# Reordering the requantisation scale computation of the final quantised feed-forward block on the Vector engine

A Trainium2 kernel in raw Bass, reviewed for correctness before it was run.

## The reference

~~~python
import numpy as np
import jax
import jax.numpy as jnp
def _softmax(x, axis=-1):
    return jax.nn.softmax(x, axis=axis)
def _gelu(x):
    return jax.nn.gelu(x, approximate=True)
def _silu(x):
    return jax.nn.silu(x)
def _sigmoid(x):
    return jax.nn.sigmoid(x)
def _layernorm(x, axis=-1, eps=1e-05):
    m = jnp.mean(x, axis=axis, keepdims=True)
    v = jnp.var(x, axis=axis, keepdims=True)
    return (x - m) / jnp.sqrt(v + eps)
def _scatter_add(tgt, idx, src, axis=0):
    return tgt.at[idx].add(src)
def _segment_sum(src, seg, n):
    return jax.ops.segment_sum(src, seg, n)
kernel_name = 'mk_xattn_ffn_d2_seqx_r8_40024c'
def setup_inputs(seed: int=0):
    np.random.seed(seed)
    _w = jnp.asarray
    def _rec_inputs():
        import jax
        import jax.numpy as jnp
        _rk = jax.random.key(seed)
        x = -0.0002928 + 1 * jax.random.normal(jax.random.fold_in(_rk, 1), (64, 64, 128), jnp.float32)
        _lenS = 64 - jax.random.randint(jax.random.fold_in(_rk, 7), (64,), 0, max(1, 64 // 4) + 1, jnp.int32)
        _lenS2 = 64 - jax.random.randint(jax.random.fold_in(_rk, 8), (64,), 0, max(1, 64 // 4) + 1, jnp.int32)
        _ctx_512P = jax.random.normal(jax.random.fold_in(_rk, 11), (64, 16, 64), jnp.float32)
        _ctx_512c = jax.random.dirichlet(jax.random.fold_in(_rk, 511), 0.3 * jnp.ones((16,), jnp.float32), (64, 64))
        _ctx_512t = jnp.einsum('bsk,bkd->bsd', _ctx_512c, _ctx_512P)
        _ctx_512t = _ctx_512t * jax.lax.rsqrt(jnp.mean(jnp.square(_ctx_512t)) + 1e-12) * 0.953939
        ctx_512 = -1.52775e-05 + 0.999936 * (_ctx_512t + 0.3 * jax.random.normal(jax.random.fold_in(_rk, 611), (64, 64, 64), jnp.float32))
        itok_BxS2xS_0_7 = jax.random.randint(jax.random.fold_in(_rk, 12), (64, 64, 64), 0, 8, jnp.int32)
        return (x, ctx_512, itok_BxS2xS_0_7)
    x, ctx_512, itok_BxS2xS_0_7 = _rec_inputs()
    def _L0_xattn_setup():
        import jax, jax.numpy as jnp
        import numpy as np
        NUM_HEADS = 16
        HEAD_DIM = 64
        Q_DIM = 128
        KV_DIM = 64
        INNER = NUM_HEADS * HEAD_DIM
        key = jax.random.key(seed)
        ks = jax.random.split(key, 7)
        B, N, M = (32, 128, 256)
        q = jax.random.normal(ks[0], (B, N, Q_DIM), dtype=jnp.float32)
        kv = jax.random.normal(ks[1], (B, M, KV_DIM), dtype=jnp.float32)
        Wq = jax.random.normal(ks[2], (Q_DIM, INNER), dtype=jnp.float32) / np.sqrt(Q_DIM)
        Wk = jax.random.normal(ks[3], (KV_DIM, INNER), dtype=jnp.float32) / np.sqrt(KV_DIM)
        Wv = jax.random.normal(ks[4], (KV_DIM, INNER), dtype=jnp.float32) / np.sqrt(KV_DIM)
        Wo = jax.random.normal(ks[5], (INNER, Q_DIM), dtype=jnp.float32) / np.sqrt(INNER)
        bo = jax.random.normal(ks[6], (Q_DIM,), dtype=jnp.float32) * 0.01
        return {'q': q, 'kv': kv, 'Wq': Wq, 'Wk': Wk, 'Wv': Wv, 'Wo': Wo, 'bo': bo}
    _L0_xattn_all = _L0_xattn_setup()
    _L0_xattn_in = {k: v for k, v in _L0_xattn_all.items() if k in ('Wq', 'Wk', 'Wv', 'Wo', 'bo')}
    del _L0_xattn_all
    def _L0_ffn_setup():
        import jax, jax.numpy as jnp
        import numpy as np
        E, K = (8, 4)
        B, S, D = (4, 128, 128)
        H = D * 2 * 4 // 3
        def _swiglu(u, w1, w2, w3):
            h = jnp.einsum('...d,hd->...h', u, w1)
            v = jnp.einsum('...d,hd->...h', u, w2)
            return jnp.einsum('...h,dh->...d', jax.nn.sigmoid(h) * h * v, w3)
        key = jax.random.key(seed)
        ks = jax.random.split(key, 9)
        std = 0.02
        return {'x': jax.random.normal(ks[0], (B, S, D), jnp.float32), 'Wg': jax.random.normal(ks[1], (E, D), jnp.float32) * std, 'routing_bias': jnp.zeros((E,), jnp.float32), 'W1': jax.random.normal(ks[2], (E, H, D), jnp.float32) * std, 'W2': jax.random.normal(ks[3], (E, H, D), jnp.float32) * std, 'W3': jax.random.normal(ks[4], (E, D, H), jnp.float32) * std, 'Ws1': jax.random.normal(ks[5], (H, D), jnp.float32) * std, 'Ws2': jax.random.normal(ks[6], (H, D), jnp.float32) * std, 'Ws3': jax.random.normal(ks[7], (D, H), jnp.float32) * std}
    _L0_ffn_all = _L0_ffn_setup()
    _L0_ffn_in = {k: v for k, v in _L0_ffn_all.items() if k in ('Wg', 'routing_bias', 'W1', 'W2', 'W3', 'Ws1', 'Ws2', 'Ws3')}
    del _L0_ffn_all
    def _L1_xattn_setup():
        import jax, jax.numpy as jnp
        import numpy as np
        key = jax.random.key(seed)
        k1, k2, k3, k4, k5 = jax.random.split(key, 5)
        B, K, S, E, I, D = (4, 2, 64, 8, 128, 256)
        x = jax.random.normal(k1, (B, S, I), dtype=jnp.float32)
        weights = jax.random.uniform(k2, (B, K, S), dtype=jnp.float32)
        ensembles = jax.random.randint(k3, (B, K, S), 0, E, dtype=jnp.int64)
        lim1 = float(np.sqrt(6.0 / (D + I)))
        proj_in = jax.random.uniform(k4, (E, D, I), dtype=jnp.float32, minval=-lim1, maxval=lim1)
        proj_out = jax.random.uniform(k5, (E, I, D), dtype=jnp.float32, minval=-lim1, maxval=lim1)
        return {'x': x, 'weights': weights, 'ensembles': ensembles, 'proj_in': proj_in, 'proj_out': proj_out}
    _L1_xattn_all = _L1_xattn_setup()
    _L1_xattn_in = {k: v for k, v in _L1_xattn_all.items() if k in ('proj_in', 'proj_out')}
    del _L1_xattn_all
    def _L1_ffn_setup():
        import jax, jax.numpy as jnp
        import numpy as np
        HIDDEN = 128
        INNER = 512
        def _weight_quant(w):
            scale = 1.0 / jnp.clip(jnp.mean(jnp.abs(w)), 1e-05)
            wq = jnp.clip(jnp.round(w * scale), -1.0, 1.0) / scale
            return w + jax.lax.stop_gradient(wq - w)
        def _act_quant(x):
            scale = 127.0 / jnp.clip(jnp.max(jnp.abs(x), axis=-1, keepdims=True), 1e-05)
            xq = jnp.clip(jnp.round(x * scale), -128.0, 127.0) / scale
            return x + jax.lax.stop_gradient(xq - x)
        def _bitlinear(x, w):
            return jnp.einsum('bsi,oi->bso', _act_quant(x), _weight_quant(w))
        key = jax.random.key(seed)
        k0, k1, k2, k3 = jax.random.split(key, 4)
        x = jax.random.normal(k0, (4, 256, HIDDEN), dtype=jnp.float32)
        w_gate = jax.random.normal(k1, (INNER, HIDDEN), dtype=jnp.float32) / np.sqrt(HIDDEN)
        w_up = jax.random.normal(k2, (INNER, HIDDEN), dtype=jnp.float32) / np.sqrt(HIDDEN)
        w_down = jax.random.normal(k3, (HIDDEN, INNER), dtype=jnp.float32) / np.sqrt(INNER)
        return {'x': x, 'w_gate': w_gate, 'w_up': w_up, 'w_down': w_down}
    _L1_ffn_all = _L1_ffn_setup()
    _L1_ffn_in = {k: v for k, v in _L1_ffn_all.items() if k in ('w_gate', 'w_up', 'w_down')}
    del _L1_ffn_all
    return {'x': x, 'ctx_512': ctx_512, 'itok_BxS2xS_0_7': itok_BxS2xS_0_7, 'L0_xattn_Wq': _L0_xattn_in['Wq'], 'L0_xattn_Wk': _L0_xattn_in['Wk'], 'L0_xattn_Wv': _L0_xattn_in['Wv'], 'L0_xattn_Wo': _L0_xattn_in['Wo'], 'L0_xattn_bo': _L0_xattn_in['bo'], 'L0_ffn_Wg': _L0_ffn_in['Wg'], 'L0_ffn_routing_bias': _L0_ffn_in['routing_bias'], 'L0_ffn_W1': _L0_ffn_in['W1'], 'L0_ffn_W2': _L0_ffn_in['W2'], 'L0_ffn_W3': _L0_ffn_in['W3'], 'L0_ffn_Ws1': _L0_ffn_in['Ws1'], 'L0_ffn_Ws2': _L0_ffn_in['Ws2'], 'L0_ffn_Ws3': _L0_ffn_in['Ws3'], 'L1_xattn_proj_in': _L1_xattn_in['proj_in'], 'L1_xattn_proj_out': _L1_xattn_in['proj_out'], 'L1_ffn_w_gate': _L1_ffn_in['w_gate'], 'L1_ffn_w_up': _L1_ffn_in['w_up'], 'L1_ffn_w_down': _L1_ffn_in['w_down']}
def reference(x, ctx_512, itok_BxS2xS_0_7, L0_xattn_Wq, L0_xattn_Wk, L0_xattn_Wv, L0_xattn_Wo, L0_xattn_bo, L0_ffn_Wg, L0_ffn_routing_bias, L0_ffn_W1, L0_ffn_W2, L0_ffn_W3, L0_ffn_Ws1, L0_ffn_Ws2, L0_ffn_Ws3, L1_xattn_proj_in, L1_xattn_proj_out, L1_ffn_w_gate, L1_ffn_w_up, L1_ffn_w_down):
    import jax
    import jax.numpy as jnp
    def _L0_xattn_ref(q, kv, Wq, Wk, Wv, Wo, bo):
        import jax, jax.numpy as jnp
        import numpy as np
        NUM_HEADS = 16
        HEAD_DIM = 64
        Q_DIM = 128
        KV_DIM = 64
        INNER = NUM_HEADS * HEAD_DIM
        B, N, _ = q.shape
        M = kv.shape[1]
        scale = HEAD_DIM ** (-0.5)
        qh = (q @ Wq).reshape(B, N, NUM_HEADS, HEAD_DIM).transpose(0, 2, 1, 3)
        kh = (kv @ Wk).reshape(B, M, NUM_HEADS, HEAD_DIM).transpose(0, 2, 1, 3)
        vh = (kv @ Wv).reshape(B, M, NUM_HEADS, HEAD_DIM).transpose(0, 2, 1, 3)
        scores = jnp.einsum('bhnd,bhmd->bhnm', qh, kh) * scale
        attn = jax.nn.softmax(scores, axis=-1)
        out = jnp.einsum('bhnm,bhmd->bhnd', attn, vh)
        out = out.transpose(0, 2, 1, 3).reshape(B, N, INNER)
        return out @ Wo + bo
    def _L0_ffn_ref(x, Wg, routing_bias, W1, W2, W3, Ws1, Ws2, Ws3):
        import jax, jax.numpy as jnp
        import numpy as np
        E, K = (8, 4)
        B, S, D = (4, 128, 128)
        H = D * 2 * 4 // 3
        def _swiglu(u, w1, w2, w3):
            h = jnp.einsum('...d,hd->...h', u, w1)
            v = jnp.einsum('...d,hd->...h', u, w2)
            return jnp.einsum('...h,dh->...d', jax.nn.sigmoid(h) * h * v, w3)
        gate = jnp.einsum('bsd,ed->bse', x, Wg) + routing_bias
        _, top_idx = jax.lax.top_k(gate, K)
        mask = jax.nn.one_hot(top_idx, E, dtype=gate.dtype).sum(-2)
        masked_gate = jnp.where(mask > 0, gate, -jnp.inf)
        probs = jax.nn.softmax(masked_gate, axis=-1)
        weights = probs * mask
        out = _swiglu(x, Ws1, Ws2, Ws3)
        h1 = jnp.einsum('bsd,ehd->ebsh', x, W1)
        h2 = jnp.einsum('bsd,ehd->ebsh', x, W2)
        eo = jnp.einsum('ebsh,edh->ebsd', jax.nn.sigmoid(h1) * h1 * h2, W3)
        out = out + jnp.einsum('ebsd,bse->bsd', eo, weights)
        return out
    def _L1_xattn_ref(x, weights, ensembles, proj_in, proj_out):
        import jax, jax.numpy as jnp
        import numpy as np
        E = proj_in.shape[0]
        h = jax.nn.relu(jnp.einsum('edi,bsi->bsed', proj_in, x))
        o = jnp.einsum('eid,bsed->bsei', proj_out, h)
        onehot = jax.nn.one_hot(ensembles, E, dtype=x.dtype)
        gate = jnp.einsum('bks,bkse->bse', weights, onehot)
        return jnp.einsum('bsei,bse->bsi', o, gate)
    def _L1_ffn_ref(x, w_gate, w_up, w_down):
        import jax, jax.numpy as jnp
        import numpy as np
        HIDDEN = 128
        INNER = 512
        def _weight_quant(w):
            scale = 1.0 / jnp.clip(jnp.mean(jnp.abs(w)), 1e-05)
            wq = jnp.clip(jnp.round(w * scale), -1.0, 1.0) / scale
            return w + jax.lax.stop_gradient(wq - w)
        def _act_quant(x):
            scale = 127.0 / jnp.clip(jnp.max(jnp.abs(x), axis=-1, keepdims=True), 1e-05)
            xq = jnp.clip(jnp.round(x * scale), -128.0, 127.0) / scale
            return x + jax.lax.stop_gradient(xq - x)
        def _bitlinear(x, w):
            return jnp.einsum('bsi,oi->bso', _act_quant(x), _weight_quant(w))
        gate = jax.nn.silu(_bitlinear(x, w_gate))
        up = _bitlinear(x, w_up)
        return _bitlinear(gate * up, w_down)
    x = x + _L0_xattn_ref(_layernorm(x, axis=-1), ctx_512, L0_xattn_Wq, L0_xattn_Wk, L0_xattn_Wv, L0_xattn_Wo, L0_xattn_bo)
    x = x + _L0_ffn_ref(_layernorm(x, axis=-1), L0_ffn_Wg, L0_ffn_routing_bias, L0_ffn_W1, L0_ffn_W2, L0_ffn_W3, L0_ffn_Ws1, L0_ffn_Ws2, L0_ffn_Ws3)
    x = x + _L1_xattn_ref(_layernorm(x, axis=-1), ctx_512, itok_BxS2xS_0_7, L1_xattn_proj_in, L1_xattn_proj_out)
    x = x + _L1_ffn_ref(_layernorm(x, axis=-1), L1_ffn_w_gate, L1_ffn_w_up, L1_ffn_w_down)
    return x
_drawn_inputs = setup_inputs
def setup_inputs(seed=0):
    import zlib
    import numpy as np
    out = dict(_drawn_inputs(seed))
    spreads = {'L0_ffn_routing_bias': (0.0, 0.8)}
    factors = {'L0_xattn_bo': 6.28,
     'L0_ffn_Wg': 8.0,
     'L0_ffn_W1': 8.0,
     'L0_ffn_W2': 8.0,
     'L0_ffn_W3': 8.0,
     'L0_ffn_Ws1': 6.921,
     'L0_ffn_Ws2': 6.826,
     'L0_ffn_Ws3': 6.819,
     'L1_ffn_w_gate': 3.4,
     'L1_ffn_w_up': 3.291,
     'L1_ffn_w_down': 3.286}
    for name, (base, spread) in spreads.items():
        noise = np.random.default_rng([zlib.crc32(name.encode()), seed]).standard_normal(out[name].shape)
        drawn = base * np.exp(spread * noise) if base else spread * noise
        out[name] = jnp.asarray(drawn.astype(out[name].dtype))
    for name, factor in factors.items():
        out[name] = (out[name] * factor).astype(out[name].dtype)
    return out
~~~

## The kernel before

This version passed the check below.

Parts that the change does not touch are left out, as marked.

~~~python
import concourse.bass as bass
from concourse import mybir
from contextlib import ExitStack
fp32 = mybir.dt.float32
f32r = mybir.dt.float32r
bf16 = mybir.dt.bfloat16
int32 = mybir.dt.int32
ALU = mybir.AluOpType
ACT = mybir.ActivationFunctionType
AX = mybir.AxisListType
B, S, D = 64, 64, 128
DC = 64
TOK = B * S
P = 128
TILES = TOK // P
CT = 4
CHUNKS = TILES // CT
CW = CT * P
BPT = P // S
HEADS, HD = 16, 64
HP = HEADS // 2
E0, H0 = 9, D * 2 * 4 // 3
ER = E0 - 1
TOPK = 4
MAIN = H0 // P
REST = H0 - MAIN * P
RU = -(-E0 * REST // P)
NU0 = E0 * MAIN + RU
REST_LAST = E0 * REST - (RU - 1) * P
REST_PIECES = [[(e, max(0, m * P - e * REST), min(REST, (m + 1) * P - e * REST) - max(0, m * P - e * REST),
# ... lines 31 to 34 left out
EPS = 1e-5
ROUND = 1.5 * 2.0 ** 23
# ... lines 37 to 48 left out
class Ring:
    def __init__(self, banks, full, free, mid=None):
        self.banks, self.full, self.free, self.mid = banks, full, free, mid
    def bank(self, k):
# ... lines 53 to 63 left out
def kernel_program(nc, x, ctx_in, itok, Wq, Wk, Wv, Wo, bo, Wg, rbias, W1, W2, W3, Ws1, Ws2, Ws3,
                   p_in, p_out, w_gate, w_up, w_down, out, phases=4):
    top = ExitStack()
    with top:
        def sb(stack, name, shape, dt=fp32):
            return stack.enter_context(nc.sbuf_tensor(name, shape, dt))
        def sem(stack, name):
            return stack.enter_context(nc.semaphore(name))
        X = sb(top, "X", [P, TILES, D])
        MV = sb(top, "MV", [P, TILES, 2])
# ... lines 74 to 80 left out
        bank = [top.enter_context(nc.psum_tensor(f"bank{i}", [P, 512], fp32)) for i in range(8)]
        x_t = x.rearrange("b s d -> (b s) d").rearrange("(t p) d -> p t d", p=P)
        out_t = out.rearrange("b s d -> (b s) d").rearrange("(t p) d -> p t d", p=P)
        def residual(dve, me, got, c):
            part = X[:, bass.ds(c * CT, CT), :]
            me.done(dve.tensor_tensor(part, got[:, :].rearrange("p (t d) -> p t d", t=CT), part, ALU.add))
        def statistics(dve, me, bs, ag, c, free=None):
            me.wait()
            for j in range(CT):
                ins = dve.bn_stats(bs[:, j, :], X[:, c * CT + j, :])
                if j == 0 and free is not None:
                    ins.then_inc(free, 1)
                else:
# ... lines 94 to 99 left out
        def finish_deviation(stack, tag):
            dev = sb(stack, f"dev{tag}", [P, TILES])
            s_var, s_dev = sem(stack, f"s_var{tag}"), sem(stack, f"s_dev{tag}")
            def variance(dve):
                dve.tensor_scalar(dev[:, :], MV[:, :, 1], EPS, None, ALU.add).then_inc(s_var, 1)
            def on_vector(dve, me):
                dve.wait_ge(s_dev, 1)
# ... lines 107 to 112 left out
        def normalise(dve, me, st, xn, c, signal):
            me.done(dve.tensor_copy(st[:, :, :], MV[:, bass.ds(c * CT, CT), :]))
            me.wait()
            for j in range(CT):
                ins = dve.tensor_scalar(xn[:, j, :], X[:, c * CT + j, :], st[:, j, 0:1], st[:, j, 1:2],
                                        ALU.subtract, ALU.mult)
            ins.then_inc(signal, 1)
        p1 = ExitStack()
        with p1:
            GH, GL = (sb(p1, n, [P, HP, P], f32r) for n in ("GH", "GL"))
            VH, VL = (sb(p1, n, [P, HP, P], f32r) for n in ("VH", "VL"))
# ... lines 124 to 244 left out
            with ExitStack() as st1:
                XH, XL = (sb(st1, n, [P, CW], f32r) for n in ("XH", "XL"))
                QH, QL = (sb(st1, n, [P, HP, CW], f32r) for n in ("QH", "QL"))
                QB = sb(st1, "QB", [P, HP, CW], bf16)
                CH, CL = (sb(st1, n, [P, CT * BPT, P], f32r) for n in ("CH", "CL"))
                CB = sb(st1, "CB", [P, CT * BPT, P], bf16)
                PT = sb(st1, "PT", [P, HP, P])
                On = sb(st1, "On", [P, HEADS, HD])
                OH, OL = (sb(st1, n, [P, HP, CW], f32r) for n in ("OH", "OL"))
# ... lines 254 to 260 left out
                R = Ring(bank[0:2], sem(st1, "r_full"), sem(st1, "r_free"), sem(st1, "r_high"))
                A = Ring(bank[2:4], sem(st1, "scores_full"), sem(st1, "scores_free"))
                T = Ring(bank[4:6], sem(st1, "scoresT_full"), sem(st1, "scoresT_free"), sem(st1, "query_high"))
                O = Ring(bank[6:8], sem(st1, "o_full"), sem(st1, "o_free"))
# ... lines 265 to 269 left out
                Q_ORDER = (1, 3, 0, 5, 2, 7, 4, 6)
                TQ, RQ = (1, 3, 5, 7, 4, 6), (0, 2)
                GRP = [(0, 3), (3, 6), (6, HP)]
# ... lines 273 to 275 left out
                def chunk_order(c, first, more, do):
# ... lines 277 to 283 left out
                    for j in range(CT):
# ... lines 285 to 287 left out
                        if j:
                            do("turn", j - 1, r, turned[j - 1], c)
                        elif not first:
                            do("back", 0, o, -1, c - 1)
                        if j == CT - 1:
                            break
                        for g in range(3):
                            do("pv", j, o, 3 * j + g, c)
                            if j and g == 0:
                                do("turn low", j - 1, r, turned[j - 1], c)
                        if j == 0 and not first:
                            do("stats", 0, o, -1, c - 1)
                        if more and j == 1:
# ... lines 301 to 329 left out
                def start_order(do):
# ... lines 331 to 337 left out
                    do("max", 1, 0, 3, 0)
                def run(eng, do, clear=lambda: None):
                    start_order(do)
                    chunk_order(0, True, True, do)
# ... lines 342 to 346 left out
                with nc.Block() as block:
# ... lines 348 to 393 left out
                    def _(pe):
                        def do(stage, j, base, k, c, needs=None):
# ... lines 396 to 410 left out
                            elif stage == "query":
                                if j == Q_ORDER[0]:
                                    R.wait_read(pe, needs)
                                K = T if j in TQ else R
# ... lines 415 to 498 left out
                    def _(act):
# ... lines 500 to 506 left out
                        def do(stage, j, base, k, c, needs=None):
# ... lines 508 to 514 left out
                            elif stage == "query":
                                K = T if j in TQ else R
# ... lines 517 to 534 left out
                    def _(pool):
                        pool.memset(one[:, :, :], 1.0).then_inc(s_one, 1)
                        pool.wait_ge(s_one, 1)
                        def do(stage, j, base, k, c, needs=None):
                            n = base + k
                            if stage == "norm":
# ... lines 541 to 544 left out
                            elif stage == "ctxT":
                                R.wait_mid(pool, n + 1)
                                pool.tensor_tensor(CB[:, :, :], raw(CH[:, :, :]), one[:, :, :].to_broadcast([P, CT * BPT, P]), ALU.mult).then_inc(s_cb, 1)
                            elif stage == "query":
                                if j in TQ:
                                    pool.wait_ge(T.mid, len(TQ) * c + TQ.index(j) + 1)
                                else:
                                    R.wait_mid(pool, n)
                                pool.tensor_tensor(QB[:, j, :], raw(QH[:, j, :]), one[:, 0, :].to_broadcast([P, CW]), ALU.mult).then_inc(s_qb, 1)
                        run(pool, do)
                    @block.vector
                    def _(dve):
# ... lines 557 to 560 left out
                        def low(hi, lo, k, n, width=512, heads=1):
# ... lines 562 to 565 left out
                            dve.tensor_tensor(lo, got, raw(hi), ALU.subtract).then_inc(R.free, 1)
                        def do(stage, j, base, k, c, needs=None):
                            n = base + k
                            if stage == "norm":
# ... lines 570 to 578 left out
                            elif stage in ("turn", "turn low"):
                                for i in (int(stage == "turn low"),):
                                    hs, q = slice(4 * i, 4 * i + 4), slice(j * P, (j + 1) * P)
                                    low(OH[:, hs, q], OL[:, hs, q], k + i, n + i, heads=4)
# ... lines 583 to 588 left out
                            elif stage == "max":
                                if not (isinstance(n, int) and n == 0):
                                    A.wait_read(dve, n - 1)
                                for i in range(2):
# ... lines 593 to 599 left out
                            elif stage == "pv":
# ... lines 601 to 606 left out
                                dve.tensor_tensor(On[:, 2 * h0:2 * h1, :], got[:, :, 0:HD],
                                                  rd[:, 2 * h0:2 * h1].rearrange("p (h a) -> p h a", a=1).to_broadcast([P, w, HD]),
                                                  ALU.mult).then_inc(O.free, 1)
                            elif stage == "back":
                                O.wait_full(dve, n)
# ... lines 612 to 619 left out
        def turn_weights(name, st, s_in, loads, items, dev, gates, load, ternary=None):
# ... lines 621 to 623 left out
            K = Ring(bank[0:6], sem(st, name + "_full"), sem(st, name + "_free"), sem(st, name + "_high"))
# ... lines 625 to 667 left out
        HALF = 64
        def experts_phase(tag, st, NU, up, down, rows, weighted, gates):
            glu = len(up(0)) == 2
            NS = max(w for w in weighted if w is not None) + 1
            NG = sum(w is not None for w in weighted)
            user = [[u for u in range(NU) if weighted[u] == s] for s in range(NS)]
            HD = 3 if glu else 4
            LAG, TURN = (3, 1) if glu else (4, 2)
            AHEAD = 5
            NORM, NORMT = (9, 12) if glu else (10, 13)
            assert NU % HD == 0 and NU % 4 == 0 and NS % 2 == 0 and CHUNKS % 2 == 0
            XH, XL = ([sb(st, f"{n}{tag}{q}", [P, CW], f32r) for q in range(2)] for n in ("XH", "XL"))
            xn, stt = sb(st, "xn" + tag, [P, CT, D]), sb(st, "stt" + tag, [P, CT, 2])
            bs, ag = sb(st, "bs" + tag, [P, CT, 6]), sb(st, "ag" + tag, [P, CT, 2])
            act1 = sb(st, "act1" + tag, [P, 2, CW]) if glu else None
            hid = sb(st, "hid" + tag, [P, HD, CW])
            HH, HL = (sb(st, n + tag, [P, HD, CW], f32r) for n in ("HH", "HL"))
            WB = sb(st, "WB" + tag, [P, 2, CW])
# ... lines 686 to 688 left out
            EO = Ring(bank[4:6], None, sem(st, "eo_free" + tag))
            R = Ring(bank[6:7], sem(st, "r_full" + tag), sem(st, "r_free" + tag), sem(st, "r_high" + tag))
            WBK = Ring(bank[7:8], sem(st, "wb_full" + tag), sem(st, "wb_free" + tag))
            s_me, s_xn, s_gated, s_hi, s_lo, s_down = (
                sem(st, n + tag) for n in ("me", "x_normal", "hidden_weighted", "h_high", "h_low", "down_done"))
            RI = gates.items
            def r_item(c, i):
                return RI * c + RI - 2 + i
            def x_item(c):
                return 0 if isinstance(c, int) and c == 0 else r_item(c - 1, 1)
            def wait_count(eng, sem_, value):
                if not (isinstance(value, int) and value <= 0):
                    eng.wait_ge(sem_, value)
            def gated(c, u):
                return c * NG + sum(w is not None for w in weighted[:u + 1])
            def order(c, q, first, last, do):
                def past(stage, u):
                    if u >= 0:
                        do(stage, u, c, q)
                    elif not first:
                        do(stage, NU + u, c - 1, 1 - q)
                for v in range(NU):
# ... lines 711 to 716 left out
                    for s in range(NS):
                        if gates.masks and user[s][0] - AHEAD == v:
                            do("mask", s, c, q)
                        if gates.masks and user[s][0] - AHEAD == v - NU and not last:
                            do("mask", s, c + 1, 1 - q)
                        if user[s][0] - 1 == v:
                            do("spread", s, c, q)
                        if user[s][0] - 1 == v - NU and not last:
                            do("spread", s, c + 1, 1 - q)
                    past("hidden", v - TURN)
                    past("down", v - LAG)
                    if v == LAG and not first:
                        do("collect", 0, c - 1, 1 - q)
                    if v == LAG + 2 and not first:
                        do("back", r_item(c, 0), c - 1, 1 - q)
                    if v == LAG + 4 and not first:
                        do("stats", r_item(c, 0), c - 1, 1 - q)
                    if not last:
                        if v == NORM:
                            do("norm", 0, c + 1, 1 - q)
                        if v == NORMT:
                            do("normT", r_item(c, 1), c + 1, 1 - q)
                        for stage, step, i in gates.stages:
                            if v == step:
                                do(stage, r_item(c, i), c + 1, 1 - q)
            def run(eng, do, clear=lambda: None):
                do("norm", 0, 0, 0)
                do("normT", 0, 0, 0)
# ... lines 745 to 763 left out
            with nc.Block() as block:
                @block.tensor
                def _(pe):
                    def do(stage, v, c, q):
                        n = c * NU + v
                        if stage == "up":
                            if v == 0:
                                R.wait_read(pe, x_item(c))
                            for i, (hi, lo) in enumerate(up(v)):
                                U = (U1, U2)[i]
# ... lines 774 to 807 left out
                def _(act):
# ... lines 809 to 812 left out
                    def do(stage, v, c, q):
# ... lines 814 to 824 left out
                        elif stage == "hidden":
                            m = rows(v)
                            wait_count(act, s_down, n + 1 - HD)
                            if weighted[v] is None:
                                U2.wait_read(act, n)
                            else:
                                act.wait_ge(s_gated, gated(c, v))
                            act.copy(HH[0:m, v % HD, :], hid[0:m, v % HD, :]).then_inc(s_hi, 1)
                        elif stage == "spread":
                            if v >= 2:
                                act.wait_ge(s_gated, gated(c, user[v - 2][-1]))
                            elif not (isinstance(c, int) and c == 0):
                                act.wait_ge(s_gated, gated(c - 1, user[NS + v - 2][-1]))
                            WBK.wait_full(act, c * NS + v)
                            act.copy(WB[:, v % 2, :], WBK.bank(0)[:, :]).then_inc(WBK.free, 1)
                        elif stage == "collect":
                            if not (isinstance(c, int) and c == 0):
                                R.wait_full(act, r_item(c, 0))
                            act.wait_ge(s_down, (c + 1) * NU)
# ... lines 844 to 851 left out
                def _(pool):
                    def do(stage, v, c, q):
                        if stage == "up" and weighted[v] is not None:
                            m, s = rows(v), weighted[v]
                            (U2 if glu else U1).wait_read(pool, c * NU + v)
                            WBK.wait_read(pool, c * NS + s)
                            pool.tensor_tensor(hid[0:m, v % HD, :], hid[0:m, v % HD, :], WB[0:m, s % 2, :],
                                               ALU.mult).then_inc(s_gated, 1)
                    run(pool, do)
                @block.vector
                def _(dve):
# ... lines 863 to 865 left out
                    def do(stage, v, c, q):
                        n = c * NU + v
                        if stage == "up" and glu:
# ... lines 869 to 872 left out
                            dve.tensor_tensor(hid[0:m, v % HD, :], U2.bank(v)[0:m, :], act1[0:m, v % 2, :],
                                              ALU.mult).then_inc(U2.free, 1)
                        elif stage == "hidden":
                            m = rows(v)
# ... lines 877 to 898 left out
        class Router:
# ... lines 900 to 947 left out
            def ready(self, pe, R, s, c):
                if s == 0:
                    R.wait_read(pe, 2 if isinstance(c, int) and c == 0 else 4 * c + 1)
            def product(self, s):
                return self.sel[:, s, :], self.WT[:, :]
# ... lines 953 to 983 left out
            def rank(self, dve, me, R, n):
# ... lines 985 to 1003 left out
                me.done(dve.tensor_tensor(self.eq[:, :, :, :], self.eq[:, :, :, :],
                                          self.lower[:, :, :].rearrange("p (a e) f -> p a e f", a=1).to_broadcast(wide), ALU.mult))
                me.wait()
                me.done(dve.tensor_tensor(self.gt[:, :, :, :], self.gt[:, :, :, :], self.eq[:, :, :, :], ALU.add))
# ... lines 1008 to 1010 left out
            def weigh(self, dve, me, c):
                ex = self.ex
                dve.wait_ge(self.s_exp, c + 1)
                me.done(dve.scalar_tensor_tensor(self.w0[:, :, :], self.w0[:, :, :], float(TOPK), ex[:, :, :], ALU.is_lt, ALU.mult))
                me.wait()
                me.done(dve.tensor_reduce(self.total[:, :], self.w0[:, :, :], AX.X, ALU.add))
# ... lines 1017 to 1019 left out
                for a in range(2):
                    ins = dve.tensor_tensor(self.wtok[:, :, a, 1:1 + ER], self.w0[:, :, :],
                                            self.total[:, :].rearrange("p (t a) -> p t a", a=1).to_broadcast([P, CT, ER]),
                                            ALU.mult)
                    if a:
                        ins.then_inc(self.s_wtok, 1)
        class Gates:
# ... lines 1027 to 1054 left out
            def here(self, eng, c):
                eng.wait_ge(*((self.s_first, 64) if isinstance(c, int) and c == 0 else (self.s_rest, 64)))
            def ready(self, pe, R, s, c):
                pe.wait_ge(self.s_mask, c * E1 + s + 1)
# ... lines 1059 to 1072 left out
            def mask(self, dve, e, c, WBK):
                n = c * E1 + e
                if e == 0:
                    dve.wait_ge(self.s_split, c + 1)
                if not (isinstance(n, int) and n < 4):
                    WBK.wait_full(dve, n - 4)
                nb = CT * BPT
                names = self.names[:, bass.ds(c * nb, nb), :].rearrange("k b s -> k (b s)")
                dve.scalar_tensor_tensor(self.masked[:, e % 4, :], names, float(e), raw(self.chl[:, c, :]),
                                         ALU.is_equal, ALU.mult).then_inc(self.s_mask, 1)
        pin_n = sb(top, "pin_n", [P, E1 * D1 // P, D])
        pout_n = sb(top, "pout_n", [D, E1, D1])
        q_n = [sb(top, "wgate_n", [P, I1 // P, D]), sb(top, "wup_n", [P, I1 // P, D]), sb(top, "wdown_n", [D, I1])]
        s_w1 = sem(top, "s_w1")
        if phases >= 2:
            with ExitStack() as st2:
# ... lines 1089 to 1118 left out
                down2 = lambda u: (W3H[0:rows(u), u, :], W3L[0:rows(u), u, :])
                weighted = [None] * MAIN + [e for e in range(ER) for _ in range(MAIN)] + [ER + m for m in range(RU)]
                experts_phase("2", st2, NU0, up2, down2, rows, weighted, gates)
        NQ = 3
        class Ternary:
# ... lines 1124 to 1130 left out
            def on_gpsimd(self, pool):
# ... lines 1132 to 1134 left out
                for n in range(NQ):
                    pool.tensor_scalar(self.wt[:, n, :], self.nat[n], self.scale[:, n:n + 1], ROUND,
                                       ALU.mult, ALU.add).then_inc(self.s_round, 1)
            def sums(self, pe):
                pe.wait_ge(self.s_one, 1)
# ... lines 1140 to 1158 left out
            def on_vector(self, dve):
# ... lines 1160 to 1164 left out
                dve.wait_ge(self.s_sum, 1)
                me.done(dve.tensor_scalar(self.mean[:, :], bank[6][:, 0:NQ], 1.0 / (I1 * D), 1e-5, ALU.mult, ALU.max))
                me.wait()
                dve.reciprocal(self.scale[:, :], self.mean[:, :]).then_inc(self.s_scale, 1)
                me.done(dve.tensor_scalar(mean127[:, :], self.mean[:, :], 1.0 / 127.0, None, ALU.mult))
                me.wait()
            def clip(self, dve):
                for n in range(NQ):
                    dve.wait_ge(self.s_round, n + 1)
                    dve.tensor_scalar(self.wt[:, n, :], self.wt[:, n, :], -ROUND, 1.0, ALU.add, ALU.min).then_inc(self.s_clip, 1)
                    dve.wait_ge(self.s_clip, n + 1)
                    dve.tensor_scalar(self.wi[:, n, :], self.wt[:, n, :], -1.0, None, ALU.max).then_inc(self.s_wi, 1)
        WQ, mean127 = [sb(top, n, [P, 4, P], bf16) for n in ("WQg", "WQu", "WQd")], sb(top, "mean127", [P, NQ])
        if phases >= 3:
            with ExitStack() as st3:
                PIH, PIL = (sb(st3, n, [D, E1 * D1], f32r) for n in ("PIH", "PIL"))
                POH, POL = (sb(st3, n, [P, E1 * D1 // P, D], f32r) for n in ("POH", "POL"))
# ... lines 1182 to 1193 left out
        if phases >= 4:
            with ExitStack() as st4:
# ... lines 1196 to 1202 left out
                qT = sb(st4, "qT", [P, CT, I1], bf16)
                a2, r2, dd = (sb(st4, n, [P, CT]) for n in ("a2", "r2", "dd"))
                dve_var, dve_dev, act_dev = finish_deviation(st4, "4")
                G = Ring(bank[0:2], sem(st4, "gate_full"), sem(st4, "gate_free"))
                U = Ring(bank[2:4], sem(st4, "up_full"), sem(st4, "up_free"))
                T = Ring(bank[4:6], sem(st4, "turn_full"), sem(st4, "turn_free"))
                Y = Ring(bank[6:7], None, sem(st4, "y_free"))
                XT = Ring(bank[7:8], sem(st4, "xt_full"), sem(st4, "xt_free"))
# ... lines 1211 to 1213 left out
                def body4(c, ups, downs, more, do):
# ... lines 1215 to 1225 left out
                        do("largest", 0, c)
                    if downs:
                        do("add", 0, c - 1)
                    if more:
                        do("xT", 0, c + 1)
                    if ups:
                        do("requant", 0, c)
                def run4(eng, do, clear=lambda: None):
                    do("quant", 0, 0)
                    do("scales", 0, 0)
                    do("xT", 0, 0)
                    body4(0, True, False, True, do)
                    clear()
                    with eng.Fori(1, CHUNKS - 1) as c:
                        body4(c, True, True, True, do)
                        clear()
                    body4(CHUNKS - 1, True, True, False, do)
                    body4(CHUNKS, False, True, False, do)
                def positive(eng, sem_, value):
                    if not (isinstance(value, int) and value <= 0):
                        eng.wait_ge(sem_, value)
                with nc.Block() as block:
                    @block.sync
                    def _(sp):
                        def store(c):
                            Y.wait_read(sp, c)
                            sp.dma_start(out_t[:, bass.ds(c * CT, CT), :], X[:, bass.ds(c * CT, CT), :]).then_inc(s_out, 16)
                        store(0)
                        with sp.Fori(1, CHUNKS) as c:
                            store(c)
                        sp.wait_ge(s_out, 16 * CHUNKS)
                    @block.tensor
                    def _(pe):
                        def do(stage, j, c):
                            n = c * CT + j
                            if stage == "xT":
                                pe.wait_ge(s_xq, c + 1)
                                XT.wait_free(pe, c)
                                for q in range(CT):
                                    ins = pe.transpose(XT.bank(0)[:, q * 64:(q + 1) * 64].bitcast(bf16), xq[:, q, :], identb[:, :])
                                ins.then_inc(XT.full, 1)
                            elif stage == "up":
                                if j == 0:
                                    XT.wait_read(pe, c)
                                for R_, w in ((G, WQ[0]), (U, WQ[1])):
                                    R_.wait_free(pe, n)
                                    pe.matmul(R_.bank(j)[:, :], xqT[:, j, :], w[:, :, :].rearrange("p k i -> p (k i)"),
                                              start=True, stop=True).then_inc(R_.full, 1)
                            elif stage == "turn":
                                pe.wait_ge(s_qb, n + 1)
                                T.wait_free(pe, n)
                                for k in range(4):
                                    ins = pe.transpose(T.bank(j)[:, k * 64:(k + 1) * 64].bitcast(bf16),
                                                       qb[:, j, k * P:(k + 1) * P], identb[:, :])
                                ins.then_inc(T.full, 1)
                            elif stage == "down":
                                T.wait_read(pe, n)
                                if j == 0:
                                    Y.wait_free(pe, c)
                                for k in range(4):
                                    ins = pe.matmul(Y.bank(0)[:, j * D:(j + 1) * D], qT[:, j, k * P:(k + 1) * P], WQ[2][:, k, :],
                                                    start=(k == 0), stop=(k == 3))
                                ins.then_inc(s_down, 1)
                        run4(pe, do)
                    @block.scalar
                    def _(act):
                        act_dev(act)
                        act.sem_inc(G.free, 2)
                        act.sem_inc(T.free, 2)
                        act.sem_inc(XT.free, 1)
                        def do(stage, j, c):
                            n = c * CT + j
                            if stage == "xT":
                                positive(act, U.full, c * CT)
                                XT.wait_full(act, c)
                                act.copy(xqT[:, :, :].rearrange("p t d -> p (t d)"), XT.bank(0)[:, 0:256].bitcast(bf16)).then_inc(XT.free, 1)
                            elif stage == "up":
                                if j == 0:
                                    act.wait_ge(s_dg, c + 1)
                                U.wait_free(act, n)
                                G.wait_full(act, n)
                                act.activation(sg[:, j % 2, :], G.bank(j)[:, :], ACT.Silu, scale=dg[:, j:j + 1]).then_inc(G.free, 1)
                            elif stage == "turn":
                                act.wait_ge(s_qr, n + 1)
                                act.activation(qb[:, j, :], qr[:, j, :], ACT.Copy, bias=-ROUND).then_inc(s_qb, 1)
                            elif stage == "down":
                                act.wait_ge(s_down, n + 1)
                                T.wait_full(act, n)
                                act.copy(qT[:, j, :], T.bank(j)[:, 0:256].bitcast(bf16)).then_inc(T.free, 1)
                        run4(act, do)
                    @block.gpsimd
                    def _(pool):
                        me = Self(pool, s_pool)
                        wide = lambda ap: ap.to_broadcast([P, CT, D])
                        me.done(pool.memset(shift[:, :, :], ROUND))
                        me.wait()
                        def do(stage, j, c):
                            if stage != "quant":
                                return
                            if isinstance(c, int) and c == 0:
                                pool.wait_ge(s_mv, 1)
                            positive(pool, s_r1, c)
                            part = bass.ds(c * CT, CT)
                            me.done(pool.tensor_tensor(xn[:, :, :], X[:, part, :], wide(MV[:, part, 0:1]), ALU.subtract))
                            me.wait()
                            pool.tensor_tensor(xn[:, :, :], xn[:, :, :], wide(MV[:, part, 1:2]), ALU.mult).then_inc(s_xn, 1)
                            pool.wait_ge(s_r1, c + 1)
                            me.done(pool.tensor_tensor(xr[:, :, :], xn[:, :, :],
                                                       wide(r1[:, :].rearrange("p (t a) -> p t a", a=1)), ALU.mult))
                            me.wait()
                            me.done(pool.tensor_tensor(xr[:, :, :], xr[:, :, :], wide(shift[:, 0:1, :]), ALU.add))
                            positive(pool, XT.full, c)
                            me.wait()
                            pool.tensor_tensor(xq[:, :, :], xr[:, :, :], wide(shift[:, 0:1, :]), ALU.subtract).then_inc(s_xq, 1)
                        run4(pool, do, me.clear)
                        me.wait()
                    @block.vector
                    def _(dve):
                        me = Self(dve, s_me)
                        dve.sem_inc(U.free, 2)
                        dve.sem_inc(Y.free, 1)
                        dve_var(dve)
                        dve.sem_inc(s_down, CT)
                        dve_dev(dve, me)
                        dve.sem_inc(s_mv, 1)
                        def do(stage, j, c):
                            n = c * CT + j
                            if stage == "quant":
                                dve.wait_ge(s_xn, c + 1)
                                me.done(dve.tensor_reduce(a1[:, :], xn[:, :, :], AX.X, ALU.max, apply_absolute_value=True))
                                me.wait()
                                me.done(dve.tensor_scalar(a1[:, :], a1[:, :], 1e-5, None, ALU.max))
                                me.wait()
                                me.done(dve.reciprocal(r1[:, :], a1[:, :]))
                                me.wait()
                                dve.tensor_scalar(r1[:, :], r1[:, :], 127.0, None, ALU.mult).then_inc(s_r1, 1)
                            elif stage == "scales":
                                positive(dve, U.free, c * CT + (0 if isinstance(c, int) and c == 0 else 2))
                                dve.tensor_scalar(dg[:, :], a1[:, :], mean127[:, 0:1], None, ALU.mult).then_inc(s_dg, 1)
                                me.done(dve.tensor_scalar(du[:, :], a1[:, :], mean127[:, 1:2], None, ALU.mult))
                                me.wait()
                            elif stage == "up":
                                G.wait_read(dve, n)
                                U.wait_full(dve, n)
                                positive(dve, s_qr, n - CT + 1)
                                dve.scalar_tensor_tensor(pr[:, j, :], U.bank(j)[:, :], du[:, j:j + 1], sg[:, j % 2, :],
                                                         ALU.mult, ALU.mult).then_inc(U.free, 1)
                            elif stage == "largest":
                                U.wait_read(dve, n + CT - 1)
                                me.done(dve.tensor_reduce(a2[:, :], pr[:, :, :], AX.X, ALU.max, apply_absolute_value=True))
                            elif stage == "requant":
                                me.wait()
                                me.done(dve.tensor_scalar(a2[:, :], a2[:, :], 1e-5, None, ALU.max))
                                me.wait()
                                me.done(dve.reciprocal(r2[:, :], a2[:, :]))
                                me.done(dve.tensor_scalar(dd[:, :], a2[:, :], mean127[:, 2:3], None, ALU.mult))
                                me.wait()
                                me.done(dve.tensor_scalar(r2[:, :], r2[:, :], 127.0, None, ALU.mult))
                                me.wait()
                                positive(dve, s_qb, n)
                                for q in range(CT):
                                    dve.tensor_scalar(qr[:, q, :], pr[:, q, :], r2[:, q:q + 1], ROUND,
                                                      ALU.mult, ALU.add).then_inc(s_qr, 1)
                            elif stage == "add":
                                dve.wait_ge(s_down, n + 2 * CT)
                                for q in range(CT):
                                    ins = dve.scalar_tensor_tensor(X[:, n + q, :], Y.bank(0)[:, q * D:(q + 1) * D], dd[:, q:q + 1],
                                                                   X[:, n + q, :], ALU.mult, ALU.add)
                                ins.then_inc(Y.free, 1)
                        run4(dve, do, me.clear)
                        me.wait()
        if phases < 4:
            with ExitStack() as fin:
                s_out = sem(fin, "s_out")
                with nc.Block() as block:
                    @block.sync
                    def _(sp):
                        for q in range(4):
                            n = TILES // 4
                            sp.dma_start(out_t[:, q * n:(q + 1) * n, :], X[:, q * n:(q + 1) * n, :]).then_inc(s_out, 16)
                        sp.wait_ge(s_out, 64)
_INS = ["x", "ctx_512", "itok_BxS2xS_0_7", "L0_xattn_Wq", "L0_xattn_Wk", "L0_xattn_Wv", "L0_xattn_Wo", "L0_xattn_bo",
        "L0_ffn_Wg", "L0_ffn_routing_bias", "L0_ffn_W1", "L0_ffn_W2", "L0_ffn_W3", "L0_ffn_Ws1", "L0_ffn_Ws2",
        "L0_ffn_Ws3", "L1_xattn_proj_in", "L1_xattn_proj_out", "L1_ffn_w_gate", "L1_ffn_w_up", "L1_ffn_w_down"]
def kernel(**inputs):
    import numpy as np
    import concourse.bacc as bacc
    from concourse.bass_utils import run_bass_kernel_spmd
    nc = bacc.Bacc("TRN2", target_bir_lowering=False, num_devices=1)
    arrays, args = {}, []
    for name in _INS:
        a = np.ascontiguousarray(inputs[name])
        arrays[f"in_{name}"] = a
        args.append(nc.dram_tensor(f"in_{name}", a.shape, mybir.dt.from_np(a.dtype), kind="ExternalInput").ap())
    args.append(nc.dram_tensor("out_0", (B, S, D), fp32, kind="ExternalOutput").ap())
    kernel_program(nc, *args)
    return run_bass_kernel_spmd(nc, [arrays], core_ids=[0]).results[0]["out_0"]
~~~

## The change

In phase 4, the Vector engine finds each token's largest hidden value, derives the scale `r2`, and rounds the hidden values for the down projection. The change moves the clamp, reciprocal and multiplication by 127 into the "largest" stage, so this short dependent chain runs before the previous chunk's residual add. The output factor `dd` stays in "requant", because that add still needs the old `dd`. An explicit wait on `Y.free` takes over the ordering between the add's reads and the new write.

~~~diff
--- before.py
+++ after.py
@@ -1372,17 +1372,19 @@
                                                          ALU.mult, ALU.mult).then_inc(U.free, 1)
                             elif stage == "largest":
                                 U.wait_read(dve, n + CT - 1)
                                 me.done(dve.tensor_reduce(a2[:, :], pr[:, :, :], AX.X, ALU.max, apply_absolute_value=True))
-                            elif stage == "requant":
                                 me.wait()
                                 me.done(dve.tensor_scalar(a2[:, :], a2[:, :], 1e-5, None, ALU.max))
                                 me.wait()
                                 me.done(dve.reciprocal(r2[:, :], a2[:, :]))
-                                me.done(dve.tensor_scalar(dd[:, :], a2[:, :], mean127[:, 2:3], None, ALU.mult))
                                 me.wait()
                                 me.done(dve.tensor_scalar(r2[:, :], r2[:, :], 127.0, None, ALU.mult))
+                            elif stage == "requant":
+                                if not (isinstance(c, int) and c == 0):
+                                    dve.wait_ge(Y.free, c + 1)
                                 me.wait()
+                                me.done(dve.tensor_scalar(dd[:, :], a2[:, :], mean127[:, 2:3], None, ALU.mult))
                                 positive(dve, s_qb, n)
                                 for q in range(CT):
                                     dve.tensor_scalar(qr[:, q, :], pr[:, q, :], r2[:, q:q + 1], ROUND,
                                                       ALU.mult, ALU.add).then_inc(s_qr, 1)
~~~

## The check

The check is the build for the chip, then a run in the instruction-level simulator with its race detector on. The run must end, and the outputs must be finite and agree with the reference within bounds. The ways it can end:

A. it passes
B. a data race: two accesses to the same memory (SBUF, PSUM or DRAM) that nothing orders, a PSUM bank conflict among them
C. a semaphore race: a wait that different increments can meet, or an increment or clear that is not ordered with a wait and can change what the wait sees
D. deadlock or hang: instructions wait on each other for ever, whether the build finds the cycle, the simulator stops, or the run times out
E. NaN or inf turns up in an output or on the way
F. wrong values: finite, but they differ from the reference by more than the check allows
G. a read of memory that was never written or still holds another tile's data, or an access out of bounds
H. the build refuses the kernel: no space, an operand or instruction that the hardware rules do not allow, or a check of the builder such as low-precision accumulation
I. the chip stops the program with an error

## The review, before the run

**`dd`, write after read.** In body `c`, "add" for `c-1` reads `dd[:, q:q + 1]`, and "requant" for `c` then overwrites `dd`.
- Previously, waits on small instructions issued after the add separated the two. Now the `me.wait()` in "requant" covers only instructions issued before the add, so it no longer orders this pair.
- The replacement is `dve.wait_ge(Y.free, c + 1)`. `Y.free` starts at 1 from `dve.sem_inc(Y.free, 1)` and gains 1 on the last of four adds per chunk. At requant `c`, the adds for chunks 0 to `c-1` have been issued, so it reaches exactly `c + 1`.
- For `c = 1` the wait is 2. For the last chunk, 31, it is 32, from 31 adds plus the initial 1. At `c = 0` there is no add and the wait is skipped.
- The last add's signal covers the other three, because the queue is strict FIFO. `normalise` relies on the same thing.

**`dd`, read after write.** The write is now `me.done` with no `me.wait()` directly after it.
- In the rolled loop, the next "largest" runs `me.wait()` on a later DVE reduction before the next add.
- The tail is tighter: after `body4(CHUNKS - 1, ...)` there is no clear, and `body4(CHUNKS, False, True, False)` goes to the add.
- The order there is transitive. `dd` precedes the `qr` writes on the same FIFO, and those increment `s_qr`. ScalarE waits `s_qr >= n + 1` and signals `s_qb`; PE transposes; ScalarE fills `qT`; PE runs "down" and increments `s_down`; the add waits `s_down >= n + 2 * CT`. With the initial `CT`, that value means every down of that chunk. The read is ordered.

**`a2`.** "requant" now reads the clamped `a2` after the add.
- That clamp was waited on inside "largest", so the value is the one used before.
- The next reduction that overwrites `a2` follows `U.wait_read(dve, n + CT - 1)`. The "up" instructions behind that wait come after the `dd` instruction on DVE, so the write after read is closed.

**`r2`.** It is now rewritten earlier.
- Its previous readers are the `qr` instructions of the preceding body. "up" waits on `s_qr` for them, and the waited reduction is later on the same queue.
- The `r2` times 127 is `me.done`, and "requant" runs `me.wait()` before `qr` reads `r2`.

**Semaphore `s_me`.** Both versions make five `me.done` calls across "largest" and "requant", so the counts stay consistent.
- The difference is that `dd`'s increment can still be in flight at `me.clear`, where previously the closing `me.wait()` had drained everything.
- This is safe if `Self.clear` waits for its count before clearing. That body is among the omitted lines and deserves the least trust. A clear without a wait would be a semaphore race.
- The twelve omitted lines before `Ring` have room for a clear that waits, then clears, then zeroes the count. The visible code does not prove it.
- The final `me.wait()` after `run4` drains the last `dd`.

**Deadlock.** The new wait needs only an add that the same engine has already issued. That add's `s_down` requirement is unchanged: chunk `c-1`'s downs depend on the previous requant's `qr`, not on this chunk's. No cycle appears.

**PSUM.** `Y.bank(0)` is still released by the final add and reacquired by `Y.wait_free(pe, c)`. The moved instructions touch SBUF only.

**Build and numerics.** There are no new shapes or dtypes. Waits on register expressions such as `c + 1` already appear in this loop. The arithmetic is the same, so rounding and the 1e-5 clamp are unchanged. All inputs are written before use: `mean127` in phase 3, `pr` by "up", and `a2` by the reduction.

Chances: A 88%, B 4%, C 5%, D 1%, E 0%, F 1%, G 0%, H 1%, I 0%.
Forecast: A.

## The result

The version passed the check.

## An earlier try

An earlier version of this change failed with a data race:

~~~text
RaceCondition: Single-core race (core 0)
WRITE(dd) without proper synchronization with prior op READ(dd) which is DVE instruction #1728, but this WRITE is only synchronized with DVE instructions through #1727.
Prior Instruction I-10660 : DVE TensorScalarPtr out=[dt.float32@X_set:R[DVE_tmp_10658][[4096, 128], [1, 128]]] in=[dt.float32@bank6_set:[[512, 128], [1, 128]], dt.float32@dd_set:[[4, 128], [1, 1]], dt.float32@X_set:R[DVE_tmp_10658][[4096, 128], [1, 128]]] op0=AluOpType.mult reverse0=False op1=AluOpType.add reverse1=False apply_transpose=False is_tensor_scalar_addr=False is_scalar_tensor_tensor=True is_tensor_tensor_scan=False negate_second_output=False 
Current Instruction I-10689 : DVE TensorScalarPtr wait:S[s4_me]>=8 out=[dt.float32@dd_set:[[4, 128], [1, 4]]] in=[dt.float32@a2_set:[[4, 128], [1, 4]], dt.float32@mean127_set+2:[[3, 128], [1, 1]]] op0=AluOpType.mult reverse0=False op1=AluOpType.bypass reverse1=False apply_transpose=False is_tensor_scalar_addr=False is_scalar_tensor_tensor=False is_tensor_tensor_scan=False negate_second_output=False  update:S[s4_me]++1
~~~

From that version to this one:

~~~diff
--- before.py
+++ after.py
@@ -1374,18 +1374,20 @@
                                 U.wait_read(dve, n + CT - 1)
                                 me.done(dve.tensor_reduce(a2[:, :], pr[:, :, :], AX.X, ALU.max, apply_absolute_value=True))
                                 me.wait()
                                 me.done(dve.tensor_scalar(a2[:, :], a2[:, :], 1e-5, None, ALU.max))
                                 me.wait()
                                 me.done(dve.reciprocal(r2[:, :], a2[:, :]))
                                 me.wait()
                                 me.done(dve.tensor_scalar(r2[:, :], r2[:, :], 127.0, None, ALU.mult))
                             elif stage == "requant":
+                                if not (isinstance(c, int) and c == 0):
+                                    dve.wait_ge(Y.free, c + 1)
                                 me.wait()
                                 me.done(dve.tensor_scalar(dd[:, :], a2[:, :], mean127[:, 2:3], None, ALU.mult))
                                 positive(dve, s_qb, n)
                                 for q in range(CT):
                                     dve.tensor_scalar(qr[:, q, :], pr[:, q, :], r2[:, q:q + 1], ROUND,
                                                       ALU.mult, ALU.add).then_inc(s_qr, 1)
                             elif stage == "add":
                                 dve.wait_ge(s_down, n + 2 * CT)
                                 for q in range(CT):
~~~

## Which parts matter

Each of these was run through the same check:

- the change without its part at lines 1376 to 1376 (from `elif stage == "requant":`) of the kernel before: deadlocked ("DeadlockException: Deadlock detected! / simulate(): machine quiescent with 10 timeline(s) still parked — deadlock: /   core 0 I-10030: parked on SemWait { wait: SyncWait { sync_type: semaphore, id: 213, ant_name: Some("y_free"), wait_mode: sem_ge_imm, wait_value: Some(2), wait_reg: None }, receive_overhead_ns: 0 }")
- the change without its part at lines 1381 to 1385 (from `me.done(dve.tensor_scalar(dd[:, :], a2[:, :], mean127[:, 2:3], None, A`) of the kernel before: gave wrong values ("output 0 (64, 64, 128): relative error 1.726e-01 (under 2e-2 is asked for); farthest at (42, 1, 24): -61.34368133544922 for -9.837667465209961")

## Why

**`dd`, write after read: the riskiest place.** In one Vector body the order is "largest" for chunk c, "add" for c-1 and "requant" for c. The add reads `dd[:, q:q + 1]` and requant then overwrites `dd`.

The earlier try had the same order without the new wait, and it raced. The tool names a READ(dd) at #1728 and a write synchronised only "through #1727", with the write waiting `S[s4_me]>=8`. The reader has `bank6_set` and `dd_set` at offset 0, so it is the q = 0 add.

The eight fits one body: three `me.done` in "quant", one in "scales" and four in the new "largest". All were issued before the add, so `me.wait()` cannot cover it. In the version before the change, the clamp was issued after the add and waited on, which covered it.

The fix is `dve.wait_ge(Y.free, c + 1)`. `Y.free` gets 1 from `dve.sem_inc(Y.free, 1)` and 1 from the last of the four adds of each chunk. TILES is 32 and CT is 4, so CHUNKS is 8. At c = 1 the wait is 2, met only by add 0. At c = 7 it is 8, from adds 0 to 6 plus the initial 1. VectorE's queue is strict FIFO (the Trainium skill, "PSUM — Partial Sum Buffer"), so the last add's increment covers all four.

A wait for `c` would be met one add early and let the race back in. A wait for `c + 2` would need an add that comes later in the same stream. Neither was run.

**`dd` must stay behind the add.** Without the part at lines 1381 to 1385 there is no "requant" branch, and the `dd` write and the `qr` writes run in "largest". The add for c-1 then multiplies by chunk c's `dd`. That run gave a relative error of 1.726e-01. The farthest element, (42, 1, 24), is token 2689, in chunk 5, which would have been scaled by chunk 6's `dd`.

**The branch must move, not be doubled.** Without the part at line 1376 the old `elif stage == "requant":` stays and the new one after it is unreachable, so `s_qr` is never incremented.
- The reported waiter needs `y_free` at 2. That fits `Y.wait_read(sp, c)` in `store(0)`, the first thing in this block's sync stream; the Ring body is not printed.
- Its supplier is the chunk 0 add on Vector. In code order that add stands after chunk 1's "up", which waits `positive(dve, s_qr, n - CT + 1)`, that is `s_qr` at 1.
- So store waits for the add, the add stands behind "up", and "up" waits for an increment that no reachable code makes.

**`dd`, read after write.** No `me.wait()` follows the write directly. In the tail the add of chunk 7 waits `s_down` at 28 + 8 = 36, which is CT initial increments plus 32 downs. Those downs depend on `s_qr`, signalled by instructions behind `dd` in the same queue.

**`r2` and `a2`.**
- "up" for j = 3 waits `s_qr` at 4c, all `qr` writes of earlier chunks, before `r2` is rewritten.
- `me.wait()` in requant orders the 127 multiply before `qr`.
- The reduction that rewrites `a2` waits on `U.free` increments issued after the `dd` instruction.

**Not settled.** The bodies of `Self.clear` and `Ring` are not printed. `dd`'s increment can be outstanding when the clear is reached. The pass shows that the detector accepted this, not by which line. No timing is shown, so any gain is unknown.

## On a chip

No chip run is shown, and the pass says nothing about speed. On a chip, the claim that the last add's increment covers the other three, and that `s_qr` covers `dd`, rests on the strict FIFO order stated for VectorE on the skill's PSUM page. The same skill's "VectorE: DVE Perf Modes" reports stale same-engine reads after writes on trn2 where no semaphore separates two consecutive operations; it reports nothing on a write after a read, which is the pair the new wait guards.

## The review in hindsight

The forecast was right. The deciding step was: "Now the `me.wait()` in "requant" covers only instructions issued before the add, so it no longer orders this pair." That is exactly the race the earlier try reported, and the review then matched `Y.free` against the add's increments instead of accepting the new wait on sight. Its transitive chain for `dd` in the tail also holds with real numbers.

One real flaw is in the count: "For the last chunk, 31, it is 32, from 31 adds plus the initial 1." CHUNKS is `TILES // CT` = 32 // 4 = 8, so the last chunk is 7 and the wait is 8, from seven adds plus one. The review seems to have used the number of tiles for the number of chunks. The formula `c + 1` holds either way, so the forecast did not suffer, but the constants at the top of the file give the right number.

Naming `Self.clear` as the least trusted place was fair, since its body is left out.

## What to carry to other kernels

When instructions move ahead of another operation on the same engine, list which later waits used to cover that operation by accident. A self-counting wait covers only what was issued no later than the instruction that makes its last counted increment, as the earlier try's "only synchronized with DVE instructions through #1727" shows. If a per-chunk scale is read by a lagging stage, keep its overwrite behind that reader and wait on the reader's own increment, with the initial credit counted in. When a branch of an `elif` chain moves, check that the stage name appears exactly once: a leftover copy starved its consumers here, and a missing one gave wrong values.
